# A change to a kernel

A Trainium2 kernel in raw Bass. Each change is traced through the code before it is run; then its result is given, and at the end why.

## The inputs

The reference program's inputs, by name, type and shape:

~~~text
x: float32 [64, 256, 256]
ctx_1024: float32 [64, 120, 256]
mask_Bx1xS2_bk0: bool [64, 1, 120]
L0_xattn_W_out: float32 [256, 256]
L0_xattn_scale: float32 []
L0_xattn_log_C: float32 []
L0_ffn_cn_w1: float32 [256, 256]
L0_ffn_cn_b1: float32 [256]
L0_ffn_cn_w2: float32 [256, 128]
L0_ffn_cn_b2: float32 [128]
L0_ffn_cn_w3: float32 [128, 64]
L0_ffn_cn_b3: float32 [64]
L0_ffn_cn_w4: float32 [64, 1]
L0_ffn_cn_b4: float32 [1]
L0_ffn_gc_w1: float32 [256, 128]
L0_ffn_gc_b1: float32 [128]
L0_ffn_gc_w2: float32 [128, 64]
L0_ffn_gc_b2: float32 [64]
L0_ffn_gc_w3: float32 [64, 1]
L0_ffn_gc_b3: float32 [1]
L0_ffn_adaptive_range: float32 [1]
~~~

## The kernel

This version passes the check below. Parts that the changes do not touch are left out, as marked.

~~~python
from contextlib import ExitStack
import concourse.bass as bass
from concourse import mybir
ALU = mybir.AluOpType
ACT = mybir.ActivationFunctionType
AX = mybir.AxisListType
F32 = mybir.dt.float32
F16 = mybir.dt.float16
U8 = mybir.dt.uint8
P = 128
EPS = 1e-5
MASKED = -1e30
EXP_ROOM = 64.0
F_SCALE = 256.0
W_SCALE = 256.0
TINY = 1e-30
def xattn_ffn_kernel(nc, x, ctx, mask, W_out, scale, log_C,
                     cn_w1, cn_b1, cn_w2, cn_b2, cn_w3, cn_b3, cn_w4, cn_b4,
                     gc_w1, gc_b1, gc_w2, gc_b2, gc_w3, gc_b3, adaptive_range, out):
    NB, S, E = x.shape
    KEYS = ctx.shape[1]
    H, DH = 16, 16
    TT = S // P
    EK = E // P
    HALF = H // 2
    GROUPS4 = 4
    ROWS = 2 * DH
    HG = 4
    NG = H // HG
    SLOT = 2 * DH
    M2, M3 = cn_w2.shape[1], cn_w3.shape[1]
    G1, G2 = gc_w1.shape[1], gc_w2.shape[1]
    GROUP = 8
    CB = 2
    CT = CB * S
    CHUNKS = GROUP // CB
    CYCLES = 3
    PASSES = CYCLES * CHUNKS
    UPDATES = (CYCLES - 1) * CHUNKS
    LAG = 3
    XR = 16
    NLOAD = 4
    BANK = 512
    NGROUPS = NB // GROUP
    with ExitStack() as stack:
        def sb(name, shape, dt=F32):
            return stack.enter_context(nc.sbuf_tensor(name, shape, dt))
        def sem(name):
            return stack.enter_context(nc.semaphore(name))
# ... lines 50 to 75 left out
        sign = sb("sign", [P, 1])
        c_tok = sb("c_tok", [P, 1])
        c_glob = sb("c_glob", [P, 1])
        neg_sign = sb("neg_sign", [P, 1])
# ... lines 80 to 106 left out
        rstd2 = sb("rstd2", [P, XR, TT])
        f_hat = sb("f_hat", [P, TT, E])
        f_t = sb("f_t", [P, EK, GROUP * S])
        v_t = sb("v_t", [P, EK, GROUP * S])
        f_sum = sb("f_sum", [P, EK, GROUP])
        h1 = sb("h1", [P, 2, EK, CT])
        h2 = sb("h2", [P, 2, CT])
        h3 = sb("h3", [P, 2, S])
        coup = sb("coup", [P, 2, CT])
        move_u = sb("move_u", [P, EK, CT])
        move_v = sb("move_v", [P, EK, CT])
        w1, w1_twist, wo_in = move_u[:, :, 0:E], move_u[:, :, E:2 * E], move_v[:, :, 0:E]
        f_hl = sb("f_hl", [P, 2, 2, EK, CT], F16)
        gh1 = sb("gh1", [P, GROUP])
        gh2 = sb("gh2", [P, GROUP])
        gth = sb("gth", [P, GROUP])
        c_batch = sb("c_batch", [P, GROUP])
        GT = TT * GROUP
        tok_th = sb("tok_th", [P, CYCLES, GT])
        tok_c = sb("tok_c", [P, CYCLES, GT])
        c12 = sb("c12", [P, GT])
        co_a2 = sb("co_a2", [P, GT])
        co_b2 = sb("co_b2", [P, GT])
        c3b2 = sb("c3b2", [P, GT])
        c3a2 = sb("c3a2", [P, GT])
        co_a3 = sb("co_a3", [P, GT])
        co_b3 = sb("co_b3", [P, GT])
        a3_r = sb("a3_r", [P, GT])
        b3_r = sb("b3_r", [P, GT])
        x_fac = sb("x_fac", [P, GT])
        x_add = sb("x_add", [P, GT])
        twisted = sb("twisted", [P, 2, TT, E])
        ps = stack.enter_context(nc.psum_tensor("ps", [P, 8, BANK], F32))
        ps_flat = ps[:].rearrange("p b n -> p (b n)")
        SCORE_BANK = 0
        PV_BANKS = (4, 5)
        TR_BANK = 6
        X_BANK = 7
        U_BANKS, V_BANKS = (0, 1), (2, 3)
        L2_BANKS = (4, 5)
        L3_BANK = TR_BANK
        SMALL_AT = S
        TOKEN_AT = S + 32
        L4_BANK = X_BANK
        L4_PAIR = (0, 1)
        def banks(first, n=1):
            return ps_flat[:, first * BANK:(first + n) * BANK]
# ... lines 154 to 178 left out
        s_oft = sem("s_oft")
        s_proj = sem("s_proj")
        s_y = sem("s_y")
        s_stats2, s_mv2, s_rstd2, s_fhat = sem("s_stats2"), sem("s_mv2"), sem("s_rstd2"), sem("s_fhat")
        s_ftr = sem("s_ftr")
        s_ft = sem("s_ft")
        s_l1 = sem("s_l1")
        s_fhi, s_flo = sem("s_fhi"), sem("s_flo")
        s_uv = sem("s_uv")
        s_h1 = sem("s_h1")
        s_l2, s_h2 = sem("s_l2"), sem("s_h2")
        s_l3, s_h3 = sem("s_l3"), sem("s_h3")
        s_l4, s_th = sem("s_l4"), sem("s_th")
        s_coup = sem("s_coup")
        s_mvu, s_upd = sem("s_mvu"), sem("s_upd")
        s_mvv, s_vupd = sem("s_mvv"), sem("s_vupd")
        s_ztok = sem("s_ztok")
        s_ttok = sem("s_ttok")
        s_coef = sem("s_coef")
        s_tw, s_fac = sem("s_tw"), sem("s_fac")
        s_glob, s_gact, s_gcs = sem("s_glob"), sem("s_gact"), sem("s_gcs")
        s_res = sem("s_res")
        COEFS = 13
        HALVES_AT = (3, 5)
        N_PARITY, N_MASK, N_BIAS, N_MAX, N_WO, N_ROW, N_SPREAD, N_SPLIT = 2, 3, 6, 11, 17, 18, 19, 28
        block = stack.enter_context(nc.Block())
        def col(ap):
            return ap.rearrange("(p a) -> p a", a=1)
        weight_loads = [
            (wo_in, W_out.rearrange("(k p) f -> p k f", p=P)),
            (w1, cn_w1.rearrange("(k p) f -> p k f", p=P)),
            (w2[:], cn_w2.rearrange("(k p) f -> p k f", p=P)),
            (w3[:], cn_w3),
            (w4col[0:M3, :], cn_w4), (w4col[M3:P, :], cn_w4),
            (g1[:], gc_w1.rearrange("(k p) f -> p k f", p=P)),
            (g2[:], gc_w2),
            (g3col[0:G2, :], gc_w3),
# ... lines 216 to 220 left out
        ]
        scalar_loads = [(scal[:, n:n + 1], one.partition_broadcast(P))
                        for n, one in enumerate((scale, log_C, cn_b4, gc_b3, adaptive_range))]
        weight_loads += scalar_loads[2:]
        n_weights = 16 * len(weight_loads)
        def slots():
            for i in range(-2, NB + LAG):
                yield "attention", i
                done = i - LAG
                if done >= 0 and (done + 1) % GROUP == 0:
                    yield "ffn", done // GROUP
        def after_ffn(i):
            return i >= GROUP + LAG and (i - LAG) % GROUP == 0
        def groups_before(i):
            return (i - LAG) // GROUP
        def paired(p):
            return p >= CHUNKS - 1
        def slot_of(p):
            return p // CHUNKS, p % CHUNKS
        @block.sync
        def _(eng):
            eng.dma_start(mask_u8[:], mask.rearrange("b a k -> b (a k)")).then_inc(s_mask, 16)
            for dst, src in scalar_loads[:2]:
                eng.dma_start(dst, src).then_inc(s_scal, 16)
            def load(b):
                if b >= XR:
                    eng.wait_ge(s_st[b % XR], 16 * (b // XR))
                if b >= NLOAD:
                    eng.wait_ge(s_stats, 2 * (b - NLOAD + 1))
                eng.dma_start(xy[:, b % XR, :], x[b].rearrange("(p t) e -> p (t e)", t=TT)) \
                   .then_inc(s_ldx[b % NLOAD], 16)
                if b >= NLOAD:
                    eng.wait_ge(s_ktr, b - NLOAD + 1)
                    eng.wait_ge(s_va, b - NLOAD + 1)
                eng.dma_start(cbuf[:, b % NLOAD, :], ctx[b]).then_inc(s_ldc[b % NLOAD], 16)
            def store(b):
                eng.wait_ge(s_res, 2 * (b + 1))
                eng.dma_start(out[b].rearrange("(p t) e -> p (t e)", t=TT), xy[:, b % XR, :]) \
                   .then_inc(s_st[b % XR], 16)
            late = []
            for kind, i in slots():
                if kind != "attention":
                    late = list(range(i * GROUP, (i + 1) * GROUP))
                    continue
                for b in late[:1]:
                    store(b)
                late = late[1:]
                if i == -2:
                    load(0)
                    load(1)
                    load(2)
                    for dst, src in weight_loads:
                        eng.dma_start(dst, src).then_inc(s_w, 16)
                elif 0 <= i + 4 < NB and i >= -1:
                    load(i + 4)
            for b in late:
                store(b)
            for n in range(XR):
                eng.wait_ge(s_st[n], 16 * (NB // XR))
        @block.gpsimd
        def _(eng):
# ... lines 282 to 292 left out
            def query_hat(b):
                eng.wait_ge(s_mv, 2 * (b + 1))
                eng.tensor_scalar(var1[:, b % 2, :], mv1[:, b % 2, :, 1], EPS, None, ALU.add).then_inc(s_var, 1)
                eng.tensor_scalar(neg1[:, b % 2, :], mv1[:, b % 2, :, 0], -1.0, None, ALU.mult).then_inc(s_neg1, 1)
                eng.wait_ge(s_var, b + 1)
# ... lines 298 to 302 left out
                for t in range(TT):
                    eng.tensor_scalar(q_hat[:, b % 2, t, :], xy[:, b % XR, t * E:(t + 1) * E],
                                      neg1[:, b % 2, t:t + 1], rstd1[:, b % 2, t:t + 1],
                                      ALU.add, ALU.mult).then_inc(s_qhat, 1)
            def values(b):
                eng.wait_ge(s_ldc[b % NLOAD], 16 * (b // NLOAD + 1))
                if b >= 3:
                    eng.wait_ge(s_pv, 2 * (b - 2))
                eng.tensor_scalar(va[:, b % 3, :, 0:DH], cbuf[:, b % NLOAD, :].rearrange("k (h d) -> k h d", d=DH),
                                  1.0, None, ALU.mult).then_inc(s_va, 1)
            def norm_2(b):
                at = b % XR
                eng.wait_ge(s_mv2, 2 * (b + 1))
                eng.tensor_scalar(var2[:, b % 2, :], mv2[:, b % 2, :, 1], EPS, None, ALU.add).then_inc(s_var2, 1)
                eng.tensor_scalar(neg2[:, at, :], mv2[:, b % 2, :, 0], -1.0, None, ALU.mult).then_inc(s_neg2, 1)
                eng.wait_ge(s_var2, b + 1)
                eng.tensor_tensor(rstd2[:, at, :], var2[:, b % 2, :], minus_half[:], ALU.pow).then_inc(s_rstd2, 1)
                eng.wait_ge(s_neg2, b + 1)
                if b:
                    eng.wait_ge(s_ftr, b)
                eng.wait_ge(s_rstd2, b + 1)
                for t in range(TT):
                    eng.tensor_scalar(f_hat[:, t, :], xy[:, at, t * E:(t + 1) * E],
                                      neg2[:, at, t:t + 1], rstd2[:, at, t:t + 1],
                                      ALU.add, ALU.mult).then_inc(s_fhat, 1)
            def coefficients(g):
                done = COEFS * g
                eng.wait_ge(s_ttok, g + 1)
                eng.wait_ge(s_gcs, g + 1)
                eng.wait_ge(s_tw, TT * GROUP * g)
                eng.wait_ge(s_fac, TT * GROUP * g)
                first = g * GROUP % XR
                def step(needs, out, *args, scalar=False):
                    nonlocal count
                    eng.wait_ge(s_coef, done + needs)
                    (eng.tensor_scalar if scalar else eng.tensor_tensor)(out, *args).then_inc(s_coef, 1)
                    count += 1
                count = 0
                by_batch = c_batch[:].unsqueeze(1).to_broadcast([P, CYCLES * TT, GROUP])
                all_c = tok_c[:].rearrange("p c (t b) -> p (c t) b", b=GROUP)
                deviation = rstd2[:, first:first + GROUP, :].rearrange("p b t -> p t b")
                neg_mean = neg2[:, first:first + GROUP, :].rearrange("p b t -> p t b")
                def tb(buf):
                    return buf[:].rearrange("p (t b) -> p t b", b=GROUP)
                c1, c2, c3 = (tok_c[:, n, :] for n in range(CYCLES))
                step(0, tok_c[:].rearrange("p c a -> p (c a)"),
                     tok_th[:].rearrange("p c a -> p (c a)"), c_tok[:, 0:1], 1.0, ALU.mult, ALU.mult,
                     scalar=True)
                step(1, all_c, all_c, by_batch, ALU.add)
                step(2, c12[:], c1, c2, ALU.mult)
                step(2, co_b2[:], c1, c2, ALU.add)
                step(3, co_a2[:], c12[:], -1.0, 1.0, ALU.mult, ALU.add, scalar=True)
                step(4, c3b2[:], c3, co_b2[:], ALU.mult)
                step(5, c3a2[:], c3, co_a2[:], ALU.mult)
                step(6, co_a3[:], co_a2[:], c3b2[:], ALU.subtract)
                step(7, co_b3[:], co_b2[:], c3a2[:], ALU.add)
                step(8, tb(a3_r), tb(co_a3), deviation, ALU.mult)
                step(9, tb(b3_r), tb(co_b3), deviation, ALU.mult)
                step(10, x_fac[:], a3_r[:], 1.0, None, ALU.add, scalar=True)
                step(10, tb(x_add), tb(a3_r), neg_mean, ALU.mult)
                assert count == COEFS
            def factors(b):
                eng.wait_ge(s_coef, COEFS * (b // GROUP + 1))
                if b >= 2:
                    eng.wait_ge(s_res, 2 * (b - 1))
                for t in range(TT):
                    one = t * GROUP + b % GROUP
                    eng.tensor_scalar(twisted[:, b % 2, t, :], xy[:, b % XR, t * E:(t + 1) * E],
                                      neg2[:, b % XR, t:t + 1], b3_r[:, one:one + 1],
                                      ALU.add, ALU.mult).then_inc(s_tw, 1)
                for t in range(TT):
                    one = t * GROUP + b % GROUP
                    eng.wait_ge(s_tw, TT * b + t + 1)
                    eng.tensor_scalar(xy[:, b % XR, t * E:(t + 1) * E], xy[:, b % XR, t * E:(t + 1) * E],
                                      x_fac[:, one:one + 1], x_add[:, one:one + 1],
                                      ALU.mult, ALU.add).then_inc(s_fac, 1)
            def low_half(g, chunk):
                number = CHUNKS * g + chunk
                eng.wait_ge(s_fhi, number + 1)
                tok, slot = slice(chunk * CT, (chunk + 1) * CT), number % 2
                eng.tensor_tensor(f_hl[:, slot, 1], f_t[:, :, tok], f_hl[:, slot, 0], ALU.subtract).then_inc(s_flo, 1)
# ... lines 384 to 408 left out
        def _(eng):
# ... lines 410 to 416 left out
            def attention_constants():
                eng.wait_ge(s_scal, 32)
                eng.tensor_scalar(u_scale[:], scal[:, 0:1], 1.0 / DH ** 0.5, None, ALU.mult) \
                   .then_inc(s_vec0, 1)
                eng.wait_ge(s_act0, 1)
                eng.tensor_scalar(shift[:], clip[:], -EXP_ROOM, 0.0, ALU.add, ALU.max).then_inc(s_vec0, 1)
                eng.wait_ge(s_pe0, 1)
                eng.wait_ge(s_vec0, 5)
                eng.tensor_scalar(exp_bias[:], banks(TR_BANK)[0:KEYS, 0:NB], MASKED, shift[0:KEYS, 0:1],
                                  ALU.mult, ALU.subtract).then_inc(s_vec0, 1)
            def weight_constants():
# ... lines 428 to 432 left out
                eng.tensor_scalar(neg_sign[:], sign[:], -1.0, None, ALU.mult).then_inc(s_vec0, 1)
                eng.tensor_reduce(w_max[:], w1, AX.XY, ALU.max, apply_absolute_value=True).then_inc(s_vec0, 1)
                eng.tensor_scalar(g3rep[0:G2, :], ones[0:G2, :], g3col[0:G2, 0:1], None, ALU.mult).then_inc(s_vec0, 1)
                eng.wait_ge(s_vec0, 7)
                eng.tensor_scalar(w4rep[0:M3, 0, :], ones[0:M3, :], w4col[0:M3, 0:1], None, ALU.mult).then_inc(s_vec0, 1)
                eng.tensor_scalar(w4rep[M3:P, 1, :], ones[M3:P, :], w4col[M3:P, 0:1], None, ALU.mult).then_inc(s_vec0, 1)
                eng.tensor_scalar(c_tok[:], scal[:, 4:5], 0.3, None, ALU.mult).then_inc(s_vec0, 1)
                eng.tensor_scalar(c_glob[:], scal[:, 4:5], 0.7, None, ALU.mult).then_inc(s_vec0, 1)
                eng.wait_ge(s_pe0, 2)
                eng.tensor_copy(wo_t[:].rearrange("p k e -> p (k e)"), banks(X_BANK)).then_inc(s_vec0, 1)
            def largest_weight():
                eng.wait_ge(s_pe0, 3)
                eng.tensor_reduce(w_row[:], banks(X_BANK)[0:1, 0:P], AX.X, ALU.max).then_inc(s_vec0, 1)
# ... lines 446 to 463 left out
            def stats(b):
                eng.wait_ge(s_ldx[b % NLOAD], 16 * (b // NLOAD + 1))
                if b:
                    eng.wait_ge(s_mv, 2 * b)
                for t in range(TT):
                    eng.bn_stats(stats1[:, t, :], xy[:, b % XR, t * E:(t + 1) * E]).then_inc(s_stats, 1)
                if b >= 2:
                    eng.wait_ge(s_qhat, 2 * (b - 1))
                for t in range(TT):
                    eng.wait_ge(s_stats, 2 * b + t + 1)
                    eng.bn_aggr(mv1[:, b % 2, t, :], stats1[:, t, :]).then_inc(s_mv, 1)
            def queries_out(b):
                eng.wait_ge(s_qtr, b + 1)
                if b >= 2:
                    eng.wait_ge(s_score, 2 * (b - 1))
                eng.tensor_copy(q_t[:, b % 2].rearrange("p k q -> p (k q)"), banks(TR_BANK)).then_inc(s_qt, 1)
            def keys_out(b):
                eng.wait_ge(s_ktr, b + 1)
                eng.tensor_tensor(k_t[:, b % 2].rearrange("p o k n -> p o (k n)"),
                                  banks(TR_BANK)[:, 0:EK * KEYS].unsqueeze(1).to_broadcast([P, 2, EK * KEYS]),
                                  parity[:].unsqueeze(2).to_broadcast([P, 2, EK * KEYS]), ALU.mult).then_inc(s_kt, 1)
            def attn_out(b, n):
                eng.wait_ge(s_pv, 2 * b + n + 1)
                if b >= 2:
                    eng.wait_ge(s_otr, b - 1)
                eng.tensor_copy(o_t[:, b % 2, 2 * n:2 * n + 2, :].rearrange("p c q -> p (c q)"),
                                banks(PV_BANKS[n])).then_inc(s_ot, 1)
            def divide(b):
                heads = banks(PV_BANKS[0], 2).rearrange("p (t h s) -> p t h s", t=TT, s=SLOT)
                eng.wait_ge(s_otr, b + 1)
                if b:
                    eng.wait_ge(s_otok, b)
                eng.reciprocal(inv_sum[:], heads[:, :, :, DH]).then_inc(s_inv, 1)
                eng.wait_ge(s_inv, b + 1)
                if b:
                    eng.wait_ge(s_oftr, b)
                eng.tensor_tensor(o_tok[:].rearrange("p t (h d) -> p t h d", d=DH), heads[:, :, :, 0:DH],
                                  inv_sum[:].unsqueeze(3).to_broadcast([P, TT, H, DH]), ALU.mult).then_inc(s_otok, 1)
            def attn_features(b):
                eng.wait_ge(s_oftr, b + 1)
                if b:
                    eng.wait_ge(s_proj, TT * b)
                eng.tensor_copy(of_t[:].rearrange("p k q -> p (k q)"), banks(X_BANK)).then_inc(s_oft, 1)
            def residual(b):
                eng.wait_ge(s_proj, TT * (b + 1))
                eng.tensor_tensor(xy[:, b % XR, :], xy[:, b % XR, :], banks(X_BANK), ALU.add).then_inc(s_y, 1)
            def stats_2(b):
                eng.wait_ge(s_y, b + 1)
                if b:
                    eng.wait_ge(s_mv2, 2 * b)
                for t in range(TT):
                    eng.bn_stats(stats2[:, t, :], xy[:, b % XR, t * E:(t + 1) * E]).then_inc(s_stats2, 1)
                if b >= 2:
                    eng.wait_ge(s_var2, b - 1)
                    eng.wait_ge(s_neg2, b - 1)
                for t in range(TT):
                    eng.wait_ge(s_stats2, 2 * b + t + 1)
                    eng.bn_aggr(mv2[:, b % 2, t, :], stats2[:, t, :]).then_inc(s_mv2, 1)
            def high_half(g, chunk):
                number = CHUNKS * g + chunk
                eng.wait_ge(s_ft, 2 * (g * GROUP + (chunk + 1) * CB))
                if number >= 2:
                    eng.wait_ge(s_l1, 2 * EK * (number - 1))
                eng.tensor_copy(f_hl[:, number % 2, 0], f_t[:, :, chunk * CT:(chunk + 1) * CT]).then_inc(s_fhi, 1)
            def couple(g, p):
                turn, chunk = UPDATES * g + p, slot_of(p)[1]
                eng.wait_ge(s_th, turn + 1)
                eng.wait_ge(s_gcs, g + 1)
                for b in range(CB):
                    c = coup[:, turn % 2, b * S:(b + 1) * S]
                    eng.tensor_scalar(c, c, c_tok[:, 0:1], c_batch[:, chunk * CB + b:chunk * CB + b + 1],
                                      ALU.mult, ALU.add).then_inc(s_coup, 1)
            def update_both(g, p):
                chunk = slot_of(p)[1]
                turn, number = UPDATES * g + p, CHUNKS * g + chunk
                tok = slice(chunk * CT, (chunk + 1) * CT)
                eng.wait_ge(s_coup, CB * (turn + 1))
                eng.wait_ge(s_uv, 2 * EK * (number + 1))
                eng.wait_ge(s_upd, EK * turn)
                eng.wait_ge(s_vupd, EK * number)
                for m in range(EK):
                    eng.tensor_tensor(move_u[:, m, :], v_t[:, m, tok], coup[:, turn % 2, :], ALU.mult) \
                       .then_inc(s_mvu, 1)
                    eng.tensor_tensor(move_v[:, m, :], f_t[:, m, tok], coup[:, turn % 2, :], ALU.mult) \
                       .then_inc(s_mvv, 1)
                    eng.wait_ge(s_mvu, EK * turn + m + 1)
                    eng.wait_ge(s_mvv, EK * number + m + 1)
                    eng.tensor_tensor(f_t[:, m, tok], f_t[:, m, tok], move_u[:, m, :], ALU.add).then_inc(s_upd, 1)
                for m in range(EK):
                    eng.tensor_tensor(v_t[:, m, tok], v_t[:, m, tok], move_v[:, m, :], ALU.subtract) \
                       .then_inc(s_vupd, 1)
            def update_u(g, p):
                chunk = slot_of(p)[1]
                turn, number = UPDATES * g + p, CHUNKS * g + chunk
                tok = slice(chunk * CT, (chunk + 1) * CT)
                eng.wait_ge(s_coup, CB * (turn + 1))
                eng.wait_ge(s_vupd, EK * (number + 1))
                eng.wait_ge(s_h1, EK * (PASSES * g + p + 1))
                eng.wait_ge(s_upd, EK * turn)
                for m in range(EK):
                    eng.tensor_tensor(move_u[:, m, :], v_t[:, m, tok], coup[:, turn % 2, :], ALU.mult) \
                       .then_inc(s_mvu, 1)
                for m in range(EK):
                    eng.wait_ge(s_mvu, EK * turn + m + 1)
                    eng.tensor_tensor(f_t[:, m, tok], f_t[:, m, tok], move_u[:, m, :], ALU.add).then_inc(s_upd, 1)
            def twist_source(b):
                eng.wait_ge(s_tw, TT * b)
                eng.wait_ge(s_coef, COEFS * NGROUPS)
                eng.wait_ge(s_res, 2 * (b - 1))
                for t in range(TT):
                    one = t * GROUP + b % GROUP
                    eng.tensor_scalar(twisted[:, b % 2, t, :], xy[:, b % XR, t * E:(t + 1) * E],
                                      neg2[:, b % XR, t:t + 1], b3_r[:, one:one + 1],
                                      ALU.add, ALU.mult).then_inc(s_tw, 1)
            def combine(b):
                eng.wait_ge(s_fac, TT * (b + 1))
                eng.wait_ge(s_tw, TT * (b + 1))
                q = E // 4
                y = xy[:, b % XR, :].rearrange("p (t a q) -> p t a q", t=TT, q=q)
                other = twisted[:, b % 2].rearrange("p t (a q) -> p t a q", q=q)
                eng.tensor_tensor(y[:, :, 0:4:3, :], y[:, :, 0:4:3, :], other[:, :, 2:0:-1, :], ALU.add).then_inc(s_res, 1)
                eng.tensor_tensor(y[:, :, 1:3, :], y[:, :, 1:3, :], other[:, :, 3::-3, :], ALU.subtract).then_inc(s_res, 1)
            late, early = [], None
            for kind, i in slots():
# ... lines 588 to 619 left out
                else:
# ... lines 621 to 625 left out
                    eng.wait_ge(s_gact, 3 * (i + 1))
                    eng.wait_ge(s_coef, COEFS * i)
                    eng.tensor_scalar(c_batch[:], gth[:], c_glob[:, 0:1], 0.1, ALU.mult, ALU.add).then_inc(s_gcs, 1)
                    for p in range(CHUNKS):
                        couple(i, p)
# ... lines 631 to 639 left out
        def _(eng):
            eng.wait_ge(s_scal, 32)
            eng.activation(clip[:], scal[:, 1:2], ACT.Exp).then_inc(s_act0, 1)
            def tanh(b, n):
                eng.wait_ge(s_score, 2 * b + n + 1)
                if b >= 2:
                    eng.wait_ge(s_pv, 2 * (b - 2) + n + 1)
                eng.activation(probs[:, b % 2, n * HALF:(n + 1) * HALF, :].rearrange("k h q -> k (h q)"),
                               banks(SCORE_BANK, 4)[0:KEYS, :], ACT.Tanh, scale=u_scale[0:KEYS, 0:1]).then_inc(s_tanh, 1)
            def exp(b, n):
                eng.wait_ge(s_tanh, 2 * b + n + 1)
                p = probs[:, b % 2, n * HALF:(n + 1) * HALF, :].rearrange("k h q -> k (h q)")
                eng.activation(p, p, ACT.Exp, scale=clip[0:KEYS, 0:1], bias=exp_bias[:, b:b + 1]).then_inc(s_exp, 1)
            def features(b):
                eng.wait_ge(s_ftr, b + 1)
                if b >= GROUP:
                    g, chunk = b // GROUP, b % GROUP // CB
                    eng.wait_ge(s_h1, EK * (PASSES * (g - 1) + (CYCLES - 1) * CHUNKS + chunk + 1))
                    eng.wait_ge(s_glob, 3 * g)
                at = b % GROUP
                for k in range(EK):
                    eng.activation(f_t[:, k, at * S:(at + 1) * S], banks(TR_BANK)[:, k * S:(k + 1) * S],
                                   ACT.Identity, scale=F_SCALE, accum_out=f_sum[:, k, at:at + 1]).then_inc(s_ft, 1)
            def gelu1(g, p):
                (cyc, chunk), n = slot_of(p), PASSES * g + p
                if n >= 2:
                    eng.wait_ge(s_l2, n - 1)
                for m in range(EK):
                    if cyc == 0:
                        eng.wait_ge(s_w, n_weights)
                        eng.wait_ge(s_vec0, N_SPLIT)
                        eng.wait_ge(s_l1, 2 * EK * (CHUNKS * g + chunk) + EK + m + 1)
                        source, by = banks(U_BANKS[m]), uv_scale[:, 0:1]
                    else:
                        eng.wait_ge(s_upd, EK * (UPDATES * g + p - CHUNKS) + m + 1)
                        source, by = f_t[:, m, chunk * CT:(chunk + 1) * CT], 1.0
                    eng.activation(h1[:, p % 2, m, :], source, ACT.Gelu, bias=b1[:, m:m + 1], scale=by) \
                       .then_inc(s_h1, 1)
            def twisted_out(g, chunk):
                number = CHUNKS * g + chunk
                tok = slice(chunk * CT, (chunk + 1) * CT)
                eng.wait_ge(s_vec0, N_SPLIT)
                if g:
                    eng.wait_ge(s_upd, EK * (UPDATES * (g - 1) + CHUNKS + chunk + 1))
                for m in range(EK):
                    eng.wait_ge(s_l1, 2 * EK * number + m + 1)
                    eng.activation(v_t[:, m, tok], banks(V_BANKS[m]), ACT.Identity, scale=uv_scale[:, 0:1]) \
                       .then_inc(s_uv, 1)
            def straight_out(g, chunk):
                number = CHUNKS * g + chunk
                tok = slice(chunk * CT, (chunk + 1) * CT)
                eng.wait_ge(s_flo, number + 1)
                for m in range(EK):
                    eng.wait_ge(s_l1, 2 * EK * number + EK + m + 1)
                    eng.activation(f_t[:, m, tok], banks(U_BANKS[m]), ACT.Identity, scale=uv_scale[:, 0:1]) \
                       .then_inc(s_uv, 1)
            def gelu2(g, p):
                n = PASSES * g + p
                eng.wait_ge(s_l2, n + 1)
                if n >= 2:
                    eng.wait_ge(s_l3, n - 1)
                eng.activation(h2[:, p % 2, :], banks(L2_BANKS[p % 2]), ACT.Gelu, bias=b2[:, 0:1]).then_inc(s_h2, 1)
            def gelu3(g, p):
                n = PASSES * g + p
                eng.wait_ge(s_l3, n + 1)
                if n >= 2:
                    eng.wait_ge(s_ztok, n - 1)
                eng.activation(h3[:, p % 2, :], banks(L3_BANK)[:, 0:S], ACT.Gelu, bias=b3[:, 0:1]).then_inc(s_h3, 1)
            def tanh4(g, p):
                turn = UPDATES * g + p
                eng.wait_ge(s_l4, turn + 1)
                if turn >= 2:
                    eng.wait_ge(s_mvu, EK * (turn - 1))
                    before, cyc_before = (turn - 2) // UPDATES, (turn - 2) % UPDATES // CHUNKS
                    if cyc_before == 0:
                        eng.wait_ge(s_mvv, EK * (CHUNKS * before + (turn - 2) % UPDATES + 1))
                source = ps[:, L4_PAIR[0]:L4_PAIR[1] + 1, 0:S] if paired(p) else ps[:, L4_BANK, :].rearrange("p (b s) -> p b s", b=CB)
                eng.activation(coup[:, turn % 2, :].rearrange("p (b s) -> p b s", b=CB), source, ACT.Tanh, scale=0.5,
                               bias=half_b4[:, 0:1]).then_inc(s_th, 1)
            def token_tanh(g):
                eng.wait_ge(s_ztok, PASSES * (g + 1))
                eng.wait_ge(s_coef, COEFS * g)
                eng.activation(tok_th[:].rearrange("p c a -> p (c a)"),
                               banks(TR_BANK)[:, TOKEN_AT:TOKEN_AT + CYCLES * GT], ACT.Tanh, scale=0.5,
                               bias=half_b4[:, 0:1]).then_inc(s_ttok, 1)
            def x_part(b):
                eng.wait_ge(s_coef, COEFS * NGROUPS)
                eng.wait_ge(s_tw, TT * (b + 1))
                eng.wait_ge(s_fac, TT * b)
                for t in range(TT):
                    one = t * GROUP + b % GROUP
                    here = xy[:, b % XR, t * E:(t + 1) * E]
                    eng.activation(here, here, ACT.Identity, scale=x_fac[:, one:one + 1],
                                   bias=x_add[:, one:one + 1]).then_inc(s_fac, 1)
            eng.wait_ge(s_vec0, N_BIAS)
            for kind, i in slots():
                if kind == "attention":
                    first = i >= GROUP + LAG and (i - LAG) % GROUP == 0
                    last = i >= LAG and (i - LAG + 1) % GROUP == 0
                    if 0 <= i < NB:
                        tanh(i, 0)
                    if 0 <= i - 1 < NB and not first:
# ... lines 742 to 747 left out
                    if last and i < NB:
                        exp(i, 1)
                else:
                    glob = banks(TR_BANK)[:, SMALL_AT:SMALL_AT + 3 * GROUP]
                    twisted_out(i, 0)
                    gelu1(i, 0)
                    straight_out(i, 0)
                    eng.wait_ge(s_glob, 3 * i + 1)
                    eng.activation(gh1[:], glob[:, 0:GROUP], ACT.Gelu, bias=gb1[:, 0:1], scale=1.0 / (S * F_SCALE)) \
                       .then_inc(s_gact, 1)
                    for p in range(CHUNKS):
# ... lines 759 to 769 left out
                        if p + 1 < CHUNKS:
                            if p == 0:
                                eng.wait_ge(s_glob, 3 * i + 3)
                                eng.wait_ge(s_gcs, i)
                                eng.activation(gth[:], glob[:, 2 * GROUP:3 * GROUP], ACT.Tanh, scale=0.5,
                                               bias=half_gb3[:, 0:1]).then_inc(s_gact, 1)
                            gelu1(i, p + 1)
# ... lines 777 to 780 left out
                    gelu1(i, CHUNKS + 1)
                    for p in range(CHUNKS + 1, PASSES + 1):
                        if p - 2 < UPDATES:
                            tanh4(i, p - 2)
                        if p <= UPDATES:
                            gelu3(i, p - 1)
                            gelu2(i, p)
                            gelu1(i, p + 1)
                        else:
                            if p + 1 < PASSES:
                                gelu1(i, p + 1)
                            if p < PASSES:
                                gelu2(i, p)
                            gelu3(i, p - 1)
# ... lines 795 to 798 left out
        def _(eng):
            eng.wait_ge(s_pool0, 3)
            eng.wait_ge(s_vec0, N_MASK)
            eng.transpose(banks(TR_BANK)[0:KEYS, 0:NB], mask_f[:], ident[0:NB, 0:NB]).then_inc(s_pe0, 1)
            def transpose_w_out():
                eng.wait_ge(s_w, n_weights)
                for k in range(EK):
                    for m in range(EK):
                        last = eng.transpose(banks(X_BANK)[:, k * E + m * P:k * E + (m + 1) * P],
                                             wo_in[:, m, k * P:(k + 1) * P], ident[:])
                last.then_inc(s_pe0, 1)
            def largest_beside():
                eng.wait_ge(s_vec0, N_MAX)
                eng.wait_ge(s_vec0, N_WO)
                eng.transpose(banks(X_BANK)[0:1, 0:P], w_max[:], ident[:]).then_inc(s_pe0, 1)
            def largest_spread():
                eng.wait_ge(s_pool0, 7)
                eng.wait_ge(s_vec0, N_ROW)
                eng.matmul(banks(X_BANK)[:, 0:1], ones[0:1, :], w_row[:], start=True, stop=True).then_inc(s_pe0, 1)
            def queries(b):
                eng.wait_ge(s_qhat, 2 * (b + 1))
# ... lines 820 to 832 left out
            def keys(b):
                eng.wait_ge(s_ldc[b % NLOAD], 16 * (b // NLOAD + 1))
                eng.wait_ge(s_qt, b + 1)
                for k in range(EK):
                    last = eng.transpose(banks(TR_BANK)[:, k * KEYS:(k + 1) * KEYS],
                                         cbuf[:, b % NLOAD, k * P:(k + 1) * P], ident[0:KEYS, 0:KEYS])
                last.then_inc(s_ktr, 1)
            def scores(b, n):
                eng.wait_ge(s_qt, b + 1)
                eng.wait_ge(s_kt, b + 1)
                if n == 0 and after_ffn(b):
                    eng.wait_ge(s_th, UPDATES * groups_before(b))
                    eng.wait_ge(s_uv, 2 * EK * CHUNKS * groups_before(b))
                elif 2 * b + n:
# ... lines 847 to 854 left out
            def weighted_values(b, n):
                eng.wait_ge(s_exp, 2 * b + n + 1)
                eng.wait_ge(s_va, b + 1)
                if after_ffn(b + 1):
                    eng.wait_ge(s_h2, PASSES * groups_before(b + 1) - 1 + n)
                elif b:
                    eng.wait_ge(s_otok, b)
# ... lines 862 to 868 left out
            def attn_to_tokens(b):
                eng.wait_ge(s_ot, 2 * (b + 1))
                for t in range(TT):
                    for c in range(NG):
                        last = eng.transpose(banks(PV_BANKS[t])[:, c * P:(c + 1) * P],
                                             o_t[:, b % 2, c, t * P:(t + 1) * P], ident[:])
                last.then_inc(s_otr, 1)
            def attn_to_features(b):
# ... lines 877 to 881 left out
                if after_ffn(b + 2):
                    eng.wait_ge(s_th, UPDATES * groups_before(b + 2))
                for k in range(EK):
                    for t in range(TT):
# ... lines 886 to 888 left out
            def project(b, t):
                eng.wait_ge(s_oft, b + 1)
                for k in range(EK):
                    last = eng.matmul(banks(X_BANK)[:, t * E:(t + 1) * E], of_t[:, k, t * P:(t + 1) * P],
                                      wo_t[:, k, :], start=(k == 0), stop=(k == EK - 1))
                last.then_inc(s_proj, 1)
            def norm_to_features(b):
                eng.wait_ge(s_fhat, 2 * (b + 1))
                nxt = b + LAG + 1
                if nxt < NB:
                    eng.wait_ge(s_kt, nxt + 1)
                else:
                    eng.wait_ge(s_ft, 2 * b)
                for k in range(EK):
                    for t in range(TT):
                        last = eng.transpose(banks(TR_BANK)[:, k * S + t * P:k * S + (t + 1) * P],
                                             f_hat[:, t, k * P:(k + 1) * P], ident[:])
                last.then_inc(s_ftr, 1)
            PRODUCTS = [(w, f, k) for w, f in ((0, 0), (0, 1), (1, 0)) for k in range(EK)]
            def layer1_twisted(g, chunk):
# ... lines 909 to 912 left out
                for m in range(EK):
                    if chunk == 0:
                        eng.wait_ge(s_tanh, 2 * min(GROUP * g + GROUP + LAG, NB))
                    else:
                        eng.wait_ge(s_uv, 2 * EK * (number - 1) + m + 1)
                    for n, (w, f, k) in enumerate(PRODUCTS):
# ... lines 919 to 921 left out
            def layer1_straight(g, chunk):
                number = CHUNKS * g + chunk
                halves = f_hl[:, number % 2]
                for m in range(EK):
                    if chunk:
                        eng.wait_ge(s_h1, EK * (PASSES * g + chunk - 1) + m + 1)
                        eng.wait_ge(s_uv, 2 * EK * (number - 1) + EK + m + 1)
                    for n, (w, f, k) in enumerate(PRODUCTS):
                        last = eng.matmul(banks(U_BANKS[m]), w1_hl[:, w, k, m * P:(m + 1) * P], halves[:, f, k, :],
                                          start=(n == 0), stop=(n == len(PRODUCTS) - 1))
                    last.then_inc(s_l1, 1)
            def layer2(g, p):
                n = PASSES * g + p
                bank = L2_BANKS[p % 2]
                if p >= 2:
                    eng.wait_ge(s_h2, n - 1)
                else:
                    eng.wait_ge(s_otok, min(GROUP * g + GROUP + LAG - 1, NB))
                for k in range(EK):
                    eng.wait_ge(s_h1, EK * n + k + 1)
                    last = eng.matmul(banks(bank), w2[:, k, :], h1[:, p % 2, k, :], start=(k == 0), stop=(k == EK - 1))
                last.then_inc(s_l2, 1)
            def layer3(g, p):
                n = PASSES * g + p
                eng.wait_ge(s_h2, n + 1)
                eng.wait_ge(s_h3, n)
                eng.wait_ge(s_gact, 3 * (g + 1))
                for b in range(CB):
                    last = eng.matmul(banks(L3_BANK)[b * M3:(b + 1) * M3, 0:S], w3[:],
                                      h2[:, p % 2, b * S:(b + 1) * S], start=True, stop=True,
                                      tile_position=(0, b * M3))
                last.then_inc(s_l3, 1)
            def layer4(g, p):
                turn = UPDATES * g + p
                eng.wait_ge(s_h3, PASSES * g + p + 1)
                if p == 0:
                    eng.wait_ge(s_y, min(GROUP * g + GROUP + LAG - 2, NB))
                else:
                    eng.wait_ge(s_th, turn)
                if paired(p):
                    eng.wait_ge(s_uv, 2 * EK * CHUNKS * (g + 1))
                for b in range(CB):
                    rows = slice(b * M3, (b + 1) * M3)
                    if paired(p):
                        last = eng.matmul(banks(L4_PAIR[b])[:, 0:S], w4rep[rows, b, :], h3[rows, p % 2, :],
                                          start=True, stop=True, tile_position=(b * M3, 0))
                    else:
                        last = eng.matmul(banks(L4_BANK)[:, b * S:(b + 1) * S], w4rep[:, b, :], h3[:, p % 2, :],
                                          start=True, stop=True)
                last.then_inc(s_l4, 1)
            def token_output(g, p):
                (cyc, chunk), n = slot_of(p), PASSES * g + p
                eng.wait_ge(s_h3, n + 1)
                for t in range(TT):
                    at = TOKEN_AT + (cyc * TT + t) * GROUP + chunk * CB
                    last = eng.matmul(banks(TR_BANK)[:, at:at + CB], h3[:, p % 2, t * P:(t + 1) * P],
                                      w4rep[:, :, 0], start=True, stop=True)
                last.then_inc(s_ztok, 1)
            def global_net(g, layer):
                dst = banks(TR_BANK)[:, SMALL_AT:SMALL_AT + 3 * GROUP]
                if layer == 0:
                    eng.wait_ge(s_ft, 2 * (g + 1) * GROUP)
                    for k in range(EK):
                        last = eng.matmul(dst[:, 0:GROUP], g1[:, k, :], f_sum[:, k, :], start=(k == 0), stop=(k == EK - 1))
                else:
                    eng.wait_ge(s_gact, 3 * g + layer)
                    if layer == 1:
                        last = eng.matmul(dst[0:G2, GROUP:2 * GROUP], g2[:], gh1[:], start=True, stop=True)
                    else:
                        last = eng.matmul(dst[:, 2 * GROUP:3 * GROUP], g3rep[0:G2, :], gh2[0:G2, :],
                                          start=True, stop=True)
                last.then_inc(s_glob, 1)
            early = None
            for kind, i in slots():
# ... lines 996 to 1019 left out
                    if 0 <= i - LAG < NB:
                        norm_to_features(i - LAG)
                    if i == 0:
                        transpose_w_out()
                    if i == 1:
                        largest_beside()
                else:
                    early = i * GROUP + GROUP + LAG
                    layer1_twisted(i, 0)
                    layer1_straight(i, 0)
                    global_net(i, 0)
                    for p in range(CHUNKS):
                        if p + 1 < CHUNKS:
                            layer1_twisted(i, p + 1)
                        if p == 0:
                            global_net(i, 1)
                        if p >= 1:
                            layer4(i, p - 1)
                            token_output(i, p - 1)
                        layer2(i, p)
                        if p + 1 < CHUNKS:
                            if p == 0:
                                global_net(i, 2)
                            layer1_straight(i, p + 1)
                            layer3(i, p)
                    layer2(i, CHUNKS)
                    layer3(i, CHUNKS - 1)
                    for p in range(CHUNKS + 1, PASSES + 2):
                        if p == PASSES and early < NB:
                            scores(early, 0)
                        if p - 2 < UPDATES:
                            layer4(i, p - 2)
                        if UPDATES < p < PASSES:
                            layer2(i, p)
                        token_output(i, p - 2)
                        if p - 1 < PASSES:
                            layer3(i, p - 1)
                        if p <= UPDATES:
                            layer2(i, p)
_INS = ['x', 'ctx_1024', 'mask_Bx1xS2_bk0', 'L0_xattn_W_out', 'L0_xattn_scale', 'L0_xattn_log_C',
        'L0_ffn_cn_w1', 'L0_ffn_cn_b1', 'L0_ffn_cn_w2', 'L0_ffn_cn_b2', 'L0_ffn_cn_w3', 'L0_ffn_cn_b3',
        'L0_ffn_cn_w4', 'L0_ffn_cn_b4', 'L0_ffn_gc_w1', 'L0_ffn_gc_b1', 'L0_ffn_gc_w2', 'L0_ffn_gc_b2',
        'L0_ffn_gc_w3', 'L0_ffn_gc_b3', 'L0_ffn_adaptive_range']
def kernel(**inputs):
    import numpy as _np
    import concourse.bacc as _bacc
    from concourse import mybir as _mybir
    from concourse.bass_utils import run_bass_kernel_spmd as _run
    nc = _bacc.Bacc("TRN2", target_bir_lowering=False, num_devices=1)
    arrays, args = {}, []
    for name in _INS:
        a = _np.ascontiguousarray(inputs[name])
        a = a.reshape(a.shape or (1,))
        arrays[f"in_{name}_dram"] = a
        args.append(nc.dram_tensor(f"in_{name}_dram", a.shape, _mybir.dt.from_np(a.dtype), kind="ExternalInput").ap())
    shape = tuple(inputs['x'].shape)
    args.append(nc.dram_tensor("out_0_dram", shape, _mybir.dt.float32, kind="ExternalOutput").ap())
# ... lines 1077 to 1080 left out
~~~

## The check

Each version is built for the chip and then run in the instruction-level simulator with its race detector on. The run must end, and the outputs must be finite and agree with the reference within bounds. A version can fail by a data race, a semaphore race, a deadlock, NaN or inf, wrong values, a read of memory that it has not written, or a refusal by the build. The simulator fills memory that was never written with NaN and refuses most reads of bytes that still belong to an earlier tile.

## Change 1, to the kernel above

~~~diff
--- before.py
+++ after.py
@@ -122,7 +122,7 @@
         gth = sb("gth", [P, GROUP])
         c_batch = sb("c_batch", [P, GROUP])
         GT = TT * GROUP
-        tok_th = sb("tok_th", [P, CYCLES, GT])
+        tok_th = sb("tok_th", [P, GT])
         tok_c = sb("tok_c", [P, CYCLES, GT])
         c12 = sb("c12", [P, GT])
         co_a2 = sb("co_a2", [P, GT])
@@ -194,6 +194,7 @@
         s_mvv, s_vupd = sem("s_mvv"), sem("s_vupd")
         s_ztok = sem("s_ztok")
         s_ttok = sem("s_ttok")
+        s_row = [sem(f"s_row{n}") for n in range(2)]
         s_coef = sem("s_coef")
         s_tw, s_fac = sem("s_tw"), sem("s_fac")
         s_glob, s_gact, s_gcs = sem("s_glob"), sem("s_gact"), sem("s_gcs")
@@ -257,9 +258,19 @@
                 eng.wait_ge(s_res, 2 * (b + 1))
                 eng.dma_start(out[b].rearrange("(p t) e -> p (t e)", t=TT), xy[:, b % XR, :]) \
                    .then_inc(s_st[b % XR], 16)
+            def coupling_rows(g):
+                if g:
+                    eng.wait_ge(s_coef, COEFS * g)
+                for p in range(UPDATES):
+                    (cyc, chunk), turn = slot_of(p), UPDATES * g + p
+                    eng.wait_ge(s_coup, CB * (turn + 1))
+                    eng.dma_start(tok_c[:, cyc, :].rearrange("p (t b) -> p t b", b=GROUP)[:, :, chunk * CB:(chunk + 1) * CB],
+                                  coup[0:1, turn % 2, :].rearrange("o (b t p) -> o p t b", b=CB, t=TT)) \
+                       .then_inc(s_row[turn % 2], 16)
             late = []
             for kind, i in slots():
                 if kind != "attention":
+                    coupling_rows(i)
                     late = list(range(i * GROUP, (i + 1) * GROUP))
                     continue
                 for b in late[:1]:
@@ -328,6 +339,8 @@
             def coefficients(g):
                 done = COEFS * g
                 eng.wait_ge(s_ttok, g + 1)
+                for parity_row in s_row:
+                    eng.wait_ge(parity_row, 16 * UPDATES // 2 * (g + 1))
                 eng.wait_ge(s_gcs, g + 1)
                 eng.wait_ge(s_tw, TT * GROUP * g)
                 eng.wait_ge(s_fac, TT * GROUP * g)
@@ -338,17 +351,15 @@
                     (eng.tensor_scalar if scalar else eng.tensor_tensor)(out, *args).then_inc(s_coef, 1)
                     count += 1
                 count = 0
-                by_batch = c_batch[:].unsqueeze(1).to_broadcast([P, CYCLES * TT, GROUP])
-                all_c = tok_c[:].rearrange("p c (t b) -> p (c t) b", b=GROUP)
+                by_batch = c_batch[:].unsqueeze(1).to_broadcast([P, TT, GROUP])
+                last_c = tok_c[:, CYCLES - 1, :].rearrange("p (t b) -> p t b", b=GROUP)
                 deviation = rstd2[:, first:first + GROUP, :].rearrange("p b t -> p t b")
                 neg_mean = neg2[:, first:first + GROUP, :].rearrange("p b t -> p t b")
                 def tb(buf):
                     return buf[:].rearrange("p (t b) -> p t b", b=GROUP)
                 c1, c2, c3 = (tok_c[:, n, :] for n in range(CYCLES))
-                step(0, tok_c[:].rearrange("p c a -> p (c a)"),
-                     tok_th[:].rearrange("p c a -> p (c a)"), c_tok[:, 0:1], 1.0, ALU.mult, ALU.mult,
-                     scalar=True)
-                step(1, all_c, all_c, by_batch, ALU.add)
+                step(0, c3, tok_th[:], c_tok[:, 0:1], 1.0, ALU.mult, ALU.mult, scalar=True)
+                step(1, last_c, last_c, by_batch, ALU.add)
                 step(2, c12[:], c1, c2, ALU.mult)
                 step(2, co_b2[:], c1, c2, ALU.add)
                 step(3, co_a2[:], c12[:], -1.0, 1.0, ALU.mult, ALU.add, scalar=True)
@@ -702,14 +713,20 @@
             def gelu3(g, p):
                 n = PASSES * g + p
                 eng.wait_ge(s_l3, n + 1)
-                if n >= 2:
-                    eng.wait_ge(s_ztok, n - 1)
+                if p < 2:
+                    if g:
+                        eng.wait_ge(s_ztok, CHUNKS * g)
+                elif p - 2 < UPDATES:
+                    eng.wait_ge(s_l4, UPDATES * g + p - 1)
+                else:
+                    eng.wait_ge(s_ztok, CHUNKS * g + p - 1 - UPDATES)
                 eng.activation(h3[:, p % 2, :], banks(L3_BANK)[:, 0:S], ACT.Gelu, bias=b3[:, 0:1]).then_inc(s_h3, 1)
             def tanh4(g, p):
                 turn = UPDATES * g + p
                 eng.wait_ge(s_l4, turn + 1)
                 if turn >= 2:
                     eng.wait_ge(s_mvu, EK * (turn - 1))
+                    eng.wait_ge(s_row[turn % 2], 16 * (turn // 2))
                     before, cyc_before = (turn - 2) // UPDATES, (turn - 2) % UPDATES // CHUNKS
                     if cyc_before == 0:
                         eng.wait_ge(s_mvv, EK * (CHUNKS * before + (turn - 2) % UPDATES + 1))
@@ -717,10 +734,9 @@
                 eng.activation(coup[:, turn % 2, :].rearrange("p (b s) -> p b s", b=CB), source, ACT.Tanh, scale=0.5,
                                bias=half_b4[:, 0:1]).then_inc(s_th, 1)
             def token_tanh(g):
-                eng.wait_ge(s_ztok, PASSES * (g + 1))
+                eng.wait_ge(s_ztok, CHUNKS * (g + 1))
                 eng.wait_ge(s_coef, COEFS * g)
-                eng.activation(tok_th[:].rearrange("p c a -> p (c a)"),
-                               banks(TR_BANK)[:, TOKEN_AT:TOKEN_AT + CYCLES * GT], ACT.Tanh, scale=0.5,
+                eng.activation(tok_th[:], banks(TR_BANK)[:, TOKEN_AT:TOKEN_AT + GT], ACT.Tanh, scale=0.5,
                                bias=half_b4[:, 0:1]).then_inc(s_ttok, 1)
             def x_part(b):
                 eng.wait_ge(s_coef, COEFS * NGROUPS)
@@ -970,10 +986,10 @@
                                           start=True, stop=True)
                 last.then_inc(s_l4, 1)
             def token_output(g, p):
-                (cyc, chunk), n = slot_of(p), PASSES * g + p
+                chunk, n = slot_of(p)[1], PASSES * g + p
                 eng.wait_ge(s_h3, n + 1)
                 for t in range(TT):
-                    at = TOKEN_AT + (cyc * TT + t) * GROUP + chunk * CB
+                    at = TOKEN_AT + t * GROUP + chunk * CB
                     last = eng.matmul(banks(TR_BANK)[:, at:at + CB], h3[:, p % 2, t * P:(t + 1) * P],
                                       w4rep[:, :, 0], start=True, stop=True)
                 last.then_inc(s_ztok, 1)
@@ -1035,7 +1051,6 @@
                             global_net(i, 1)
                         if p >= 1:
                             layer4(i, p - 1)
-                            token_output(i, p - 1)
                         layer2(i, p)
                         if p + 1 < CHUNKS:
                             if p == 0:
@@ -1051,7 +1066,8 @@
                             layer4(i, p - 2)
                         if UPDATES < p < PASSES:
                             layer2(i, p)
-                        token_output(i, p - 2)
+                        if p - 2 >= UPDATES:
+                            token_output(i, p - 2)
                         if p - 1 < PASSES:
                             layer3(i, p - 1)
                         if p <= UPDATES:
~~~

### Trace

1. The diff, hunk by hunk.
- `tok_th` shrinks from `[P, CYCLES, GT]` to `[P, GT]`, with GT = 16.
- Two semaphores `s_row[0]`, `s_row[1]` are new.
- The sync engine gains `coupling_rows(g)`: eight DMAs per group, partition 0 of `coup` to `tok_c[:, cyc, ...]`. It is called at each "ffn" slot.
- `coefficients` waits on both `s_row`; steps 0 and 1 now cover only `c3`.
- `gelu3` replaces its `s_ztok` wait by three cases on `s_l4` or `s_ztok`.
- `tanh4` waits on `s_row[turn % 2]`.
- `token_tanh` counts CHUNKS per group and reads GT columns of TR_BANK.
- `token_output` drops the cycle from its column; its calls remain only for passes 8 to 11.

2. Constants: GROUP = 8, CB = 2, CHUNKS = 4, CYCLES = 3, PASSES = 12, UPDATES = 8. With `ROWS` and the weight views, S = TT·P; `f_t` chunks and `BANK` = 512 = CT give S = 256, TT = 2. So `turn` = 8g + p, and its parity equals that of p.

3. Is row 0 of `coup` the quantity that the old path put in `tok_c`? `layer4` multiplies `w4rep[rows, b, :]` (the weight copied across columns) by `h3`, so every output partition holds the same logit per token. `tanh4` applies scale 0.5 and `half_b4`, as `token_tanh` does. `couple` then forms `c * c_tok + c_batch[chunk * CB + b]`, which is old step 0 plus old step 1. The value agrees, so steps 0 and 1 on `c3` alone are enough.

4. Does the layout agree? `coup` column is b·256 + t·128 + p. The source `"o (b t p) -> o p t b"` walks p, t, b. The destination is `tok_c[p, cyc, t*8 + chunk*2 + b]`. `token_output` uses `h3[:, p % 2, t * P:(t + 1) * P]` as stationary, so partition p is token t·128 + p, column t·8 + chunk·2 + b. For p = 0: cyc 0, chunk 0; p = 5: cyc 1, chunk 1, columns 2, 3, 10, 11; p = 7: cyc 1, chunk 3. Four chunks of two cover all 16 columns of c1 and c2. `c3` is written whole by step 0. Nothing in `tok_c` is read unwritten.

5. Is the DMA legal? Source steps of 1, 128 and 256 elements stay inside partition 0's row; the destination takes its partitions from dim 0. The Trainium skill's warning concerns later dims that step partitions or leave the row; neither happens: the largest source element offset is 127 + 128 + 256 = 511 in a 512-wide row. Both sides hold 512 elements. The source's last dim is strided, which the skill says lowers to one descriptor per element: slow, and far below 65,535 per engine. The source keeps a leading `o` of size 1, so the shapes are [1,128,2,2] against [128,2,2]. Whether the builder matches these by squeezing the unit dim, and balances a strided innermost dim, no printed line shows. This stays a residual risk, not a finding.

6. Does the DMA read finished `coup`? `couple` increments `s_coup` twice per turn, and the DMA waits `CB * (turn + 1)`: turn 0 needs 2, turn 7 needs 16, turn 8 needs 18. Vector issues couples in turn order, and every increment is needed to reach the count. Ordered.

7. Is `coup` overwritten while the DMA reads? `tanh4` at turn 2 waits `s_row[0]` >= 16, turn 3 waits `s_row[1]` >= 16, turn 9 waits `s_row[1]` >= 64. Same-parity turns before turn 9 are 1, 3, 5, 7: four DMAs, 64. Exact. The next writer, `couple`, follows that tanh through `s_th`. Vector's reads during the DMA are reads only.

8. Could two DMAs share a semaphore in flight, so that partial increments mix? DMA for turn t+2 waits for `couple` t+2, which waits for tanh t+2, which waits for the full count of DMA t. One per parity is in flight, so each count has one meaning. This is the reason for two semaphores, and it closes the semaphore-race question.

9. `coefficients(g)` waits `16 * 8 // 2 * (g + 1)` = 64, 128, ... on each parity: all four DMAs of each. The next group's DMAs wait `s_coef >= 13 * g`, so they cannot overwrite c1 or c2 under a reader. All thirteen steps feed that count and each increments on completion. `count == COEFS` still holds: the number of steps is unchanged.

10. `h3` reuse. For p = 0, 1 of group g, the former readers are `token_output` 10 and 11 of g−1, and the wait is 4g, all of them. For p = 2 the reader is `layer4(0)`: wait 8g + 1. For p = 9 it is `layer4(7)`: wait 8g + 8. For p = 10 it is `token_output(8)`: wait 4g + 1; p = 11: 4g + 2. No removed reader remains, so the old count's replacement is complete.

11. Can these waits close a cycle? `gelu3(p)` needs `layer3(p)`. In the first loop, iteration p issues `layer4(p-1)` before `layer3(p)`; in the second, iteration p+1 issues `layer4(p-1)` or `token_output(p-1)` before `layer3(p)`. The needed p−2 product is always earlier on the tensor queue. No cycle.

12. TR_BANK conflicts: `token_output(8)` waits `s_h3` for `gelu3(8)` and precedes `layer3(9)`, so `gelu3(9)` cannot read the bank until it is complete; the skill says matmuls complete in order. `token_tanh` waits 4(g+1), which is after `token_output(11)`; columns 288 to 303 are filled by chunks 0 to 3. Removing the earlier calls removes accesses; `layer4`, `layer2` and `layer3` hold their own waits on `s_h3`, `s_th` and `s_h2`.

13. Does the blocked sync queue starve someone? Before `coupling_rows(0)` comes slot 10 with `load(14)`. The group's tensor code reaches at most `scores(11, 0)`. Load 15 moves behind the FFN; `norm_to_features` shows keys(i+1) belong to slot i, so slot 11 after the FFN needs batch 12 there. Stores 0 to 7 take slots 11 to 18, before `coupling_rows(1)`. The last group's stores follow its rows. The hidden Vector and Pool slot bodies are partly left out; nothing printed needs a later load.

14. Other counts: `tok_th` is rewritten after `s_coef >= 13g`, after its reader. `step(1)` pairs [P, 2, 8] with a [P, 2, 8] broadcast. Legal for Pool, in SBUF only.

15. No fault follows from the printed lines. The riskiest access is the SBUF-to-SBUF read of `coup`, closed by `eng.wait_ge(s_row[turn % 2], 16 * (turn // 2))` and by the `s_coup` wait. What remains uncertain is whether the builder accepts the strided four-dim source. The forecast is a pass, with a build refusal as the main alternative.

Verdict before the run: it passes the check (chance of passing: 73 in 100).

### Result

The version was refused by the build.

~~~text
ValueError: Your last dimension for coup ap.ap=[[1024, 1], [1, 128], [128, 2], [256, 2]] isn't contiguous! This results in O(n) DMAs for 1 element each. Fix or silence with `dma_start(..., allow_slow_non_contiguous=True)` or `with nc.allow_non_contiguous_dma(reason=...)`, which add [1, 1] padding
  line 1093, in kernel: xattn_ffn_kernel(nc, *args)
  line 241, in xattn_ffn_kernel: @block.sync
  line 273, in _: coupling_rows(i)
  line 267, in coupling_rows: eng.dma_start(tok_c[:, cyc, :].rearrange("p (t b) -> p t b", b=GROUP)[:, :, chunk * CB:(chunk + 1) * CB],
~~~

## Trying a fix

The message gives the source pattern of `coup`: `[1024, 1]`, `[1, 128]`, `[128, 2]`, `[256, 2]`. The last pair is b, step S = 256, where the build wants step 1. It comes from `"o (b t p) -> o p t b"`, added by the change in `coupling_rows`. The destination ends in b at step 1 and takes p from dim 0, so only the source offends. Ending the source in p would break the pairing with that destination. A repair can put the values of one p side by side, t before b, in the row. Storing `coup` as (p t b) does this with no new buffer, copy or semaphore. Its writer `tanh4`, `couple`, and the products in `update_both` and `update_u` must then use the same layout. No other printed DMA of the change has this slip.

~~~diff
--- before.py
+++ after.py
@@ -239,4 +239,8 @@
         def slot_of(p):
             return p // CHUNKS, p % CHUNKS
+        def by_token(ap):
+            return ap.rearrange("p (b t q) -> p b t q", b=CB, t=TT)
+        def coup_at(turn):
+            return coup[:, turn % 2, :].rearrange("p (q t b) -> p b t q", b=CB, t=TT)
         @block.sync
         def _(eng):
@@ -266,5 +270,5 @@
                     eng.wait_ge(s_coup, CB * (turn + 1))
                     eng.dma_start(tok_c[:, cyc, :].rearrange("p (t b) -> p t b", b=GROUP)[:, :, chunk * CB:(chunk + 1) * CB],
-                                  coup[0:1, turn % 2, :].rearrange("o (b t p) -> o p t b", b=CB, t=TT)) \
+                                  coup[0:1, turn % 2, :].rearrange("o (p t b) -> o p t b", b=CB, t=TT)) \
                        .then_inc(s_row[turn % 2], 16)
             late = []
@@ -542,5 +546,5 @@
                 eng.wait_ge(s_gcs, g + 1)
                 for b in range(CB):
-                    c = coup[:, turn % 2, b * S:(b + 1) * S]
+                    c = coup[:, turn % 2, :].rearrange("p (a b) -> p b a", b=CB)[:, b, :]
                     eng.tensor_scalar(c, c, c_tok[:, 0:1], c_batch[:, chunk * CB + b:chunk * CB + b + 1],
                                       ALU.mult, ALU.add).then_inc(s_coup, 1)
@@ -554,7 +558,7 @@
                 eng.wait_ge(s_vupd, EK * number)
                 for m in range(EK):
-                    eng.tensor_tensor(move_u[:, m, :], v_t[:, m, tok], coup[:, turn % 2, :], ALU.mult) \
+                    eng.tensor_tensor(by_token(move_u[:, m, :]), by_token(v_t[:, m, tok]), coup_at(turn), ALU.mult) \
                        .then_inc(s_mvu, 1)
-                    eng.tensor_tensor(move_v[:, m, :], f_t[:, m, tok], coup[:, turn % 2, :], ALU.mult) \
+                    eng.tensor_tensor(by_token(move_v[:, m, :]), by_token(f_t[:, m, tok]), coup_at(turn), ALU.mult) \
                        .then_inc(s_mvv, 1)
                     eng.wait_ge(s_mvu, EK * turn + m + 1)
@@ -573,5 +577,5 @@
                 eng.wait_ge(s_upd, EK * turn)
                 for m in range(EK):
-                    eng.tensor_tensor(move_u[:, m, :], v_t[:, m, tok], coup[:, turn % 2, :], ALU.mult) \
+                    eng.tensor_tensor(by_token(move_u[:, m, :]), by_token(v_t[:, m, tok]), coup_at(turn), ALU.mult) \
                        .then_inc(s_mvu, 1)
                 for m in range(EK):
@@ -732,5 +736,5 @@
                         eng.wait_ge(s_mvv, EK * (CHUNKS * before + (turn - 2) % UPDATES + 1))
                 source = ps[:, L4_PAIR[0]:L4_PAIR[1] + 1, 0:S] if paired(p) else ps[:, L4_BANK, :].rearrange("p (b s) -> p b s", b=CB)
-                eng.activation(coup[:, turn % 2, :].rearrange("p (b s) -> p b s", b=CB), source, ACT.Tanh, scale=0.5,
+                eng.activation(coup_at(turn), source.rearrange("p b (t q) -> p b t q", t=TT), ACT.Tanh, scale=0.5,
                                bias=half_b4[:, 0:1]).then_inc(s_th, 1)
             def token_tanh(g):
~~~

The source pattern now ends in b at step 1, and the destination already did, so the refusal should go. All printed accesses of `coup` use column 4q + 2t + b, and the semaphore counts and buffer sizes are unchanged. The products use three free dims, as `combine` already does. New risks are the three-free-dim activation from PSUM and, hidden by the first refusal, the shapes [1, 128, 2, 2] against [128, 2, 2]. A left-out ordering fault could also still show. Chance of passing: 66 in 100.

The patched version passed the check.

The patched version passed, so the build accepts the [1, 128, 2, 2] source against [128, 2, 2] and the three-free-dim activation from PSUM; it was not run on a chip. The patch cures the fault: the source's last dim now has step 1. It keeps one DMA per turn and every semaphore count, adds no wait and gives up no part of the change. Its hunks belong together, and none was tested alone.

## Why change 1 failed

The rule that decides comes from the build: in raw Bass, as here, `dma_start` refuses an operand whose last dimension is not contiguous unless the call or `with nc.allow_non_contiguous_dma(reason=...)` allows it. The Trainium skill's DMA page gives the reason behind it: such a dim lowers to one descriptor per element, and the page advises rearranging so that the last dim is contiguous.

Before the change no DMA read `coup`. The per-token values reached `tok_c` through the matmuls of `token_output`, the tanh and a Pool step, where a step between elements is no ground for refusal.

On a chip. The build refuses this version, so no program exists and nothing reaches a chip.

The trace in hindsight. Step 5 went wrong. It wrote "The source's last dim is strided, which the skill says lowers to one descriptor per element: slow", then took that stride as a cost and weighed it against the 65,535 limit. Step 4 already had the step of 256 in its formula and named `b` as the last dim walked. Step 5 also calls the row 512 wide: 512 is one turn's slot and the partition row is 1024, so its offset bound holds but the width is wrong.

Step 5 then doubted the size-1 `o` and the balancing of a strided innermost dim, and left both as a residual risk, "not a finding". The size-1 `o` was harmless: the patched version keeps it and passes. Step 15 ended on a pass although it named a build refusal of that source as the main alternative.

The patched version keeps one DMA per turn and the counts of steps 6 to 10, and the check found no race or deadlock with them.

To carry over. When a change adds a plain DMA in raw Bass through a rearranged or sliced view, write out the step of the last dim on each side; if that dim is not contiguous, as with the step of 256 here, expect a build refusal unless the call or `with nc.allow_non_contiguous_dma(reason=...)` allows it.
